# A change to a kernel

A Trainium2 kernel in Tile. Each change is traced through the code before it is run; then its result is given, and at the end why.

## The kernel

This version passes the check below. Parts that the changes do not touch are left out, as marked.

~~~python
import heapq
import itertools
import math
from contextlib import ExitStack
import concourse.bass as bass
import concourse.tile as tile
from concourse import mybir
from concourse._compat import with_exitstack
from concourse.masks import make_identity
F32 = mybir.dt.float32
F32R = mybir.dt.float32r
AF = mybir.ActivationFunctionType
ALU = mybir.AluOpType
AX = mybir.AxisListType
PSUM = bass.MemoryType.PSUM
DRAM = bass.MemoryType.DRAM
P = 128
T = 512
GROUP = 8
HEADS = 8
D = 32
QUAD = 4
KG = HEADS * D // P
EPS = 1e-5
def group_norm_scales(nc, small, psum, tag, stats, gmat, eps_t):
    out = []
    for k in range(stats.shape[1]):
        mv = small.tile([P, 2], F32, name="gn_mv")
        nc.vector.bn_aggr(mv, stats[:, k, :, :].rearrange("p a s -> p (a s)"))
        ps = psum.tile([P, T], F32, name="gn_mean_ps", tag=tag)
        nc.tensor.matmul(ps[:, 0:1], lhsT=gmat, rhs=mv[:, 0:1], start=True, stop=True)
        sc = small.tile([P, 2], F32, name="gn_sc", bufs=4)
        nc.vector.tensor_copy(sc[:, 0:1], ps[:, 0:1])
        d = small.tile([P, 1], F32, name="gn_d")
        nc.vector.tensor_sub(d, mv[:, 0:1], sc[:, 0:1])
        e = small.tile([P, 1], F32, name="gn_e")
        nc.vector.scalar_tensor_tensor(e, d, d, mv[:, 1:2], ALU.mult, ALU.add)
        ps2 = psum.tile([P, T], F32, name="gn_var_ps", tag=tag)
        nc.tensor.matmul(ps2[:, 0:1], lhsT=gmat, rhs=e, start=True, stop=True)
        sd = small.tile([P, 1], F32, name="gn_sd")
        nc.scalar.activation(sd, ps2[:, 0:1], AF.Sqrt, bias=eps_t)
        nc.vector.reciprocal(sc[:, 1:2], sd)
        out.append(sc)
    return out
class Slots:
    def __init__(self):
        self.now = 0
        self.waiting = []
    def start(self, slot, gen):
        self.waiting.append([slot, gen])
    def run(self):
        for entry in list(self.waiting):
            if entry[0] <= self.now:
                try:
                    entry[0] = self.now + (next(entry[1]) or 1)
                except StopIteration:
                    self.waiting.remove(entry)
        self.now += 1
class Ring:
    def __init__(self, pool, shape, name, bufs, dtype=F32, free=False):
        self.make = lambda: pool.tile(shape, dtype, name=name, tag=name, bufs=bufs)
        self.bufs, self.free = bufs, free
        self.asked = 0
        self.given = []
class Buf:
    def __init__(self, ring=None, parts=1, tile=None):
        self.ring, self.parts, self.tile = ring, parts, tile
        self.left, self.free, self.given = 0, 0.0, False
    def __getitem__(self, part):
        return (self, part)
class Plan:
    HANDOVER = 0.2
    TABLE = 1.3
    TABLES = {"exp": "natural_log_exp_and_others", "gelu": "gelu_and_others", "silu": "silu_and_others"}
    class Task:
        pass
    def __init__(self, nc):
        self.nc = nc
        self.tasks = []
        self.writer, self.readers = {}, {}
    @staticmethod
    def keys(items):
        for item in items:
            if isinstance(item, Buf):
                for part in range(item.parts):
                    yield item, part
            else:
                yield item
    def add(self, engine, due, cost, emit, reads=(), writes=(), tables=(), lands=0.0):
        if engine == "SP" and due < 32:
            cost = min(cost, 0.8)
        task = Plan.Task()
        task.engine, task.due, task.cost, task.emit = engine, due, cost, emit
        task.tables, task.lands, task.at = tables, lands, len(self.tasks)
        deps = set()
        reads, writes = list(self.keys(reads)), list(self.keys(writes))
        for key in reads:
            deps.add(self.writer.get(key))
        for key in writes:
            deps.add(self.writer.get(key))
            deps.update(self.readers.get(key, ()))
        for key in reads:
            self.readers.setdefault(key, []).append(task)
        for key in writes:
            self.writer[key], self.readers[key] = task, []
        deps -= {None, task}
        task.deps, task.behind = len(deps), []
        task.ready, task.start = 0.0, None
        for dep in deps:
            dep.behind.append(task)
        task.bufs = list({id(b): b for b, _ in reads + writes}.values())
        for buf in task.bufs:
            if buf.ring and not buf.left:
                buf.turn = buf.ring.asked
                buf.ring.asked += 1
            buf.left += 1
        self.tasks.append(task)
    def room(self, task, now):
        for buf in task.bufs:
            ring = buf.ring
            if not ring or buf.given:
                continue
            if not ring.free and len(ring.given) < buf.turn:
                return False
            if len(ring.given) >= ring.bufs:
                old = ring.given[-ring.bufs]
                if old.left or old.free > now:
                    return False
        return True
    def order(self):
        waiting = {}
        for task in self.tasks:
            waiting.setdefault(task.engine, [])
            if not task.deps:
                waiting[task.engine].append(task)
        free = dict.fromkeys(waiting, 0.0)
        times, now = [0.0], 0.0
        table = None
        out = []
        dues = sorted(self.tasks, key=lambda task: task.due)
        oldest = 0
        while len(out) < len(self.tasks):
            now = heapq.heappop(times)
            while times and times[0] <= now:
                heapq.heappop(times)
            for engine, tasks in waiting.items():
                if free[engine] > now:
                    continue
                while dues[oldest].start is not None and oldest + 1 < len(dues):
                    oldest += 1
                best = None
                for task in tasks:
                    if task.ready <= now and task.due <= dues[oldest].due + HORIZON:
                        rank = (task.due + (SWITCH if task.tables and table not in task.tables else 0), task.at)
                        if (best is None or rank < best[0]) and self.room(task, now):
                            best = rank, task
                if best is None:
                    continue
                task = best[1]
                tasks.remove(task)
                out.append(task)
                task.table = None
                end = now + task.cost
                if task.tables and table not in task.tables:
                    table = task.table = task.tables[0]
                    end += self.TABLE
                task.start = now
                free[engine] = end
                done = end + task.lands
                heapq.heappush(times, end)
                heapq.heappush(times, now)
                task.new = [buf for buf in task.bufs if buf.ring and not buf.given]
                for buf in task.new:
                    buf.ring.given.append(buf)
                    buf.given = True
                for buf in task.bufs:
                    buf.left -= 1
                    buf.free = max(buf.free, done + self.HANDOVER)
                    if not buf.left:
                        heapq.heappush(times, buf.free)
                for other in task.behind:
                    other.deps -= 1
                    other.ready = max(other.ready, done + (0 if other.engine == engine else self.HANDOVER))
                    if not other.deps:
                        waiting[other.engine].append(other)
                        heapq.heappush(times, other.ready)
        return out
    def issue(self):
        for task in self.order():
            if task.table:
                self.nc.scalar.preload_act_table_set(self.TABLES[task.table])
            for buf in task.new:
                buf.tile = buf.ring.make()
            task.emit()
SWITCH = 6
HORIZON = 24
QKV = 16
@with_exitstack
def mamba_stage(ctx, tc, xs, stats_out, consts, w, outs, scratch):
    nc = tc.nc
    ident, gmat, lnmat, eps_t = consts
    IMAGES = len(xs)
    C, L = xs[0].shape
    KC = C // P
    NT = L // T
    DI = w["conv_w"].shape[0]
    KD = DI // P
    R = w["W_dtT"].shape[0]
    NP = w["W_xpT"].shape[1]
    N = (NP - R) // 2
    HID = w["W1T"].shape[1]
    KH = HID // P
    TAPS = w["conv_w"].shape[2]
    HALO = TAPS - 1
    NQ = N // QUAD
    PQ = P // QUAD
    LOW = 64
    NS = LOW + NP
    wp = ctx.enter_context(tc.tile_pool(name="l0w", bufs=1))
    sb = ctx.enter_context(tc.tile_pool(name="l0s", bufs=2))
    dr = ctx.enter_context(tc.tile_pool(name="l0d", bufs=2, space=DRAM))
    ps = ctx.enter_context(tc.tile_pool(name="l0ps", bufs=2, space=PSUM))
    def ring(name, bufs, n=1, pool=None, rows=P, dtype=F32, free=False):
        return Ring(pool or sb, [rows, T] if n == 1 else [rows, n, T], name, bufs, dtype, free)
    mm = ring("mm", 3, pool=ps, free=True)
    r_yn, r_u, r_z = ring("yn", 3, KC), ring("u", KD + 1), ring("z", KD)
    r_xm = Ring(sb, [P, HALO + T], "xm", 3)
    r_tmp = ring("tmp", 3, free=True)
    r_lw, r_dt = ring("lw", 2), ring("dt", 2)
    r_dtr, r_dtur = ring("dt_rep", 4, 2), ring("dtu_rep", 4, 2)
    r_b, r_c = ring("b", NQ), ring("c", NQ)
    r_da0, r_da1 = ring("da0", 3), ring("da1", 2, pool=ps)
    r_bn, r_dbu1 = ring("bn", 2, pool=ps), ring("dbu1", 3)
    r_h, r_y = ring("h", 5, 2), ring("y", 1, pool=ps)
    r_proj, r_bc = ring("proj", 2), ring("bc", 1, rows=NP)
    r_hid, r_xb = ring("hid", 1, KH), ring("x_back", 1, KC)
    r_gn = Ring(sb, [P, 8], "gn", 2)
    plan = Plan(nc)
    add = plan.add
    def image_tile(x, t):
        return x.rearrange("(k p) l -> p k l", p=P)[:, :, bass.ts(t, T)]
    stats_in = [wp.tile([P, KC, NT, nc.vector.BN_STATS_DIM], F32, name=f"stats_in{b}") for b in range(IMAGES)]
    stats_bufs = [Buf(parts=KC * NT, tile=s) for s in stats_in + stats_out]
    def first(b, t, due):
        xt = Buf(r_h)
        load = lambda: nc.sync.dma_start(xt.tile, image_tile(xs[b], t))
        stats = lambda k: nc.vector.bn_stats(stats_in[b][:, k, t, :], xt.tile[:, k, :])
        if b == 0:
            xt.tile = r_h.make()
            load()
            for k in range(KC):
                stats(k)
            return
        add("SP", due, 0.8, load, [], [xt], lands=3.0)
        for k in range(KC):
            add("DVE", due, 0.7, lambda k=k: stats(k), [xt], [stats_bufs[b][k * NT + t]])
    with tc.manual_schedule():
        for t in range(NT):
            first(0, t, 0)
    def load_rows(name, src, k):
        t = wp.tile([P, k, src.shape[1]], F32, name=name)
        nc.sync.dma_start(t, src.rearrange("(k p) f -> p k f", p=P))
        return t
    def load_vec(name, src, k):
        t = wp.tile([P, k], F32, name=name)
        nc.sync.dma_start(t, src.rearrange("(k p) -> p k", p=P))
        return t
    gamma = load_vec("gamma", w["gamma"], KC)
    beta = load_vec("beta", w["beta"], KC)
    conv_w = wp.tile([P, KD, TAPS], F32, name="conv_w")
    nc.sync.dma_start(conv_w, w["conv_w"].rearrange("(k p) o t -> p k (o t)", p=P))
    conv_b = load_vec("conv_b", w["conv_b"], KD)
    w_in = load_rows("w_in", w["W_inT"], KC)
    w_xp = load_rows("w_xp", w["W_xpT"], KD)
    b_dt = load_vec("b_dt", w["b_dt"], KD)
    neg_a = wp.tile([P, KD, QUAD, NQ], F32, name="neg_a")
    nc.sync.dma_start(neg_a, w["A_log"].rearrange("p (k j q) -> p k j q", k=KD, j=QUAD))
    w_dt32 = r_yn.make()[:R, 0, :]
    nc.sync.dma_start(w_dt32, w["W_dtT"])
    pick32 = r_yn.make()[:NS, 0, :]
    nc.sync.dma_start(pick32, w["pick"])
    d_vec = load_vec("d_vec", w["D"], KD)
    perm = r_yn.make()[:, 0, 0:P]
    nc.sync.dma_start(perm, w["perm"])
    sum4 = wp.tile([P, PQ], F32, name="sum4")
    nc.sync.dma_start(sum4, w["sum4"])
    b_1 = load_vec("b_1", w["b1"], KH)
    b_2 = load_vec("b_2", w["b2"], KC)
    nc.scalar.activation(neg_a, neg_a, AF.Exp)
    nc.vector.tensor_scalar_mul(neg_a, neg_a, -1.0)
    diag_d = wp.tile([P, KD, P], F32, name="diag_d")
    for k in range(KD):
        nc.vector.tensor_scalar_mul(diag_d[:, k, :], perm, d_vec[:, k : k + 1])
    taps = wp.tile([P, KD, TAPS, P], F32, name="taps")
    for k in range(KD):
        for j in range(TAPS):
            nc.vector.tensor_scalar_mul(taps[:, k, j, :], ident, conv_w[:, k, j : j + 1])
    w_dt = wp.tile([NS, 2, DI], F32R, name="w_dt")
    nc.gpsimd.memset(w_dt.bitcast(F32), 0.0)
    pick = wp.tile([NS, NQ, P], F32R, name="pick")
    for row in (0, LOW):
        rows = slice(row, row + R)
        nc.vector.tensor_copy(w_dt[rows, 0, :], w_dt32)
        nc.vector.tensor_sub(w_dt[rows, 1, :], w_dt32, w_dt[rows, 0, :].bitcast(F32))
    nc.vector.tensor_copy(pick.rearrange("r q p -> r (q p)"), pick32)
    projs = [wp.tile([NS, T], F32R, name=f"proj{i}") for i in range(2)]
    for t in projs:
        nc.gpsimd.memset(t.bitcast(F32), 0.0)
    r_proj.make = itertools.cycle(projs).__next__
    w_out, w_1, w_2 = (
        wp.tile([P, k, C if name != "w_1" else HID], F32, name=name)
        for name, k in (("w_out", KD), ("w_1", KC), ("w_2", KH))
    )
    late_buf = Buf()
    def load_late():
        nc.sync.dma_start(b_qkv, w["qkv_b"].rearrange("(k p) -> p k", p=P))
        for tile_, name in ((w_out, "W_outT"), (w_1, "W1T"), (w_2, "W2T")):
            nc.sync.dma_start(tile_, w[name].rearrange("(k p) f -> p k f", p=P))
    state = wp.tile([P, IMAGES, KD, QUAD, NQ], F32, name="state")
    nc.vector.memset(state, 0.0)
    halo = wp.tile([P, IMAGES, KD, HALO], F32, name="halo")
    nc.vector.memset(halo, 0.0)
    state_buf = Buf(parts=IMAGES * KD * QUAD * NQ, tile=state)
    halo_buf = Buf(parts=IMAGES * KD, tile=halo)
    scales = wp.tile([P, IMAGES + 1, KC, 2], F32, name="scales")
    scales_buf = Buf(parts=(IMAGES + 1) * KC, tile=scales)
    stored = [Buf() for _ in range(IMAGES * NT)]
    b_qkv = wp.tile([P, 3 * KC], F32, name="b_qkv")
    def matmul(out, pairs):
        for i, (lhsT, rhs) in enumerate(pairs):
            nc.tensor.matmul(out, lhsT=lhsT, rhs=rhs, start=(i == 0), stop=(i == len(pairs) - 1))
    def group_norm(b, k, due):
        s = Buf(r_gn)
        p1, p2 = Buf(mm), Buf(mm)
        out = scales_buf[b * KC + k]
        def aggregate():
            nc.vector.bn_aggr(s.tile[:, 0:2], (stats_in + stats_out)[b][:, k, :, :].rearrange("p a s -> p (a s)"))
        def spread():
            nc.vector.tensor_copy(s.tile[:, 2:3], p1.tile[:, 0:1])
            nc.vector.tensor_sub(s.tile[:, 3:4], s.tile[:, 0:1], s.tile[:, 2:3])
            nc.vector.scalar_tensor_tensor(
                s.tile[:, 4:5], s.tile[:, 3:4], s.tile[:, 3:4], s.tile[:, 1:2], ALU.mult, ALU.add
            )
        def root():
            nc.scalar.activation(s.tile[:, 5:6], p2.tile[:, 0:1], AF.Ln, bias=eps_t)
            nc.scalar.activation(scales[:, b, k, 1:2], s.tile[:, 5:6], AF.Exp, scale=-0.5)
        def shift():
            nc.vector.scalar_tensor_tensor(
                scales[:, b, k, 0:1], s.tile[:, 2:3], -1.0, scales[:, b, k, 1:2], ALU.mult, ALU.mult
            )
        add("DVE", due, 0.4, aggregate, [stats_bufs[b][k * NT + t] for t in range(NT)], [s])
        add("PE", due, 0.4, lambda: matmul(p1.tile[:, 0:1], [(gmat, s.tile[:, 0:1])]), [s], [p1])
        add("DVE", due, 0.6, spread, [p1], [s])
        add("PE", due, 0.4, lambda: matmul(p2.tile[:, 0:1], [(gmat, s.tile[:, 4:5])]), [s], [p2])
        add("ACT", due, 0.6, root, [p2], [s, out], ("exp",))
        add("DVE", due, 0.2, shift, [s], [out])
    class Tile:
        pass
    tiles = [Tile() for _ in range(IMAGES * NT)]
    STEPS = KD * NQ * 2
    def front(i):
        b, t = divmod(i, NT)
        d = tiles[i]
        due = i * STEPS
        yn = d.yn = Buf(r_yn, KC)
        def norm(k):
            y = yn.tile[:, k, :]
            nc.scalar.activation(y, y, AF.Identity, bias=scales[:, b, k, 0:1], scale=scales[:, b, k, 1:2])
        add("SP", due - 46, 1.7, lambda: nc.sync.dma_start(yn.tile, image_tile(xs[b], t)), [], [yn], lands=3.3)
        for k in range(KC):
            add("ACT", due - 41, 0.75, lambda k=k: norm(k), [yn[k], scales_buf[b * KC + k]], [yn[k]])
        mean = Buf(mm)
        add("PE", due - 40, 1.8, lambda: matmul(mean.tile, [(lnmat, yn.tile[:, k, :]) for k in range(KC)]), [yn], [mean])
        sq = [Buf(r_tmp) for _ in range(KC)]
        var = Buf(mm)
        for k in range(KC):
            def centre(k=k):
                nc.vector.tensor_sub(yn.tile[:, k, :], yn.tile[:, k, :], mean.tile)
            add("DVE", due - 39, 0.7, centre, [mean], [yn[k]])
            square = lambda k=k: nc.scalar.activation(sq[k].tile, yn.tile[:, k, :], AF.Square)
            add("ACT", due - 38, 0.65, square, [yn[k]], [sq[k], var] if k == 0 else [sq[k]])
        def rstd():
            nc.scalar.activation(var.tile, var.tile, AF.Ln, bias=eps_t)
            nc.scalar.activation(var.tile, var.tile, AF.Exp, scale=-0.5)
        add("PE", due - 37, 1.9, lambda: matmul(var.tile, [(lnmat, s.tile) for s in sq]), sq, [var])
        add("ACT", due - 36, 1.25, rstd, [], [var], ("exp",))
        for k in range(KC):
            def scale(k=k):
                y = yn.tile[:, k, :]
                nc.vector.scalar_tensor_tensor(y, y, gamma[:, k : k + 1], var.tile, ALU.mult, ALU.mult)
            def shift(k=k):
                y = yn.tile[:, k, :]
                nc.scalar.activation(y, y, AF.Identity, bias=beta[:, k : k + 1])
            add("DVE", due - 35, 0.75, scale, [var], [yn[k]])
            add("ACT", due - 34, 0.75, shift, [], [yn[k]])
        d.u = [Buf(r_u) for _ in range(KD)]
        for k in range(KD):
            conv(d, b, k, due - 33 + 4 * k)
        pp, bc = Buf(mm), Buf(r_bc)
        proj = d.proj = Buf(r_proj)
        d.bc = Buf(parts=1)
        def project():
            matmul(pp.tile[:NP, :], [(w_xp[:, k, :], d.u[k].tile) for k in range(KD)])
        def halves():
            nc.vector.tensor_sub(proj.tile[LOW:NS, :], pp.tile[:NP, :], proj.tile[:NP, :].bitcast(F32))
        def store_bc():
            d.bc.tile = dr.tile([2 * N, T], F32, name="bc_dram")
            nc.sync.dma_start(d.bc.tile, bc.tile[R:NP, :])
        add("PE", due - 14, 3.6, project, d.u, [pp, proj, bc])
        add("ACT", due - 13, 0.6, lambda: nc.scalar.copy(proj.tile[:NP, :], pp.tile[:NP, :]), [pp], [proj])
        add("ACT", due - 13, 0.6, lambda: nc.scalar.copy(bc.tile, pp.tile[:NP, :]), [pp], [bc])
        add("SP", due - 12, 0.4, store_bc, [bc], [d.bc], lands=1.6)
        add("DVE", due - 12, 0.7, halves, [pp, proj], [proj])
        d.dt, d.dtu = [None] * KD, [None] * KD
        for k in range(KD):
            softplus(d, k, due - 12 + 3 * k + (4 if k else 0))
    def conv(d, b, k, due):
        px, pc, xm = Buf(mm), Buf(mm), Buf(r_xm, 2)
        h = halo_buf[b * KD + k]
        def project():
            matmul(px.tile, [(w_in[:, c, bass.ts(k, P)], d.yn.tile[:, c, :]) for c in range(KC)])
        def convolve():
            matmul(pc.tile, [(taps[:, k, j, :], xm.tile[:, j : j + T]) for j in range(TAPS)])
        def silu():
            nc.scalar.activation(d.u[k].tile, pc.tile, AF.Silu, bias=conv_b[:, k : k + 1])
        add("PE", due, 1.8, project, [d.yn], [px, xm])
        add("POOL", due, 0.2, lambda: nc.gpsimd.tensor_copy(xm.tile[:, 0:HALO], halo[:, b, k, :]), [h], [xm[0]])
        add("ACT", due + 1, 0.6, lambda: nc.scalar.copy(xm.tile[:, HALO:], px.tile), [px], [xm[1]])
        add("POOL", due + 2, 0.2, lambda: nc.gpsimd.tensor_copy(halo[:, b, k, :], xm.tile[:, T:]), [xm], [h])
        add("PE", due + 2, 3.6, convolve, [xm], [pc, d.u[k]])
        add("ACT", due + 4, 0.6, silu, [pc], [d.u[k]], ("silu",))
    def softplus(d, k, due):
        pd, dt, lw, w1 = Buf(mm), Buf(r_dt), Buf(r_lw), Buf(r_tmp)
        bias = b_dt[:, k : k + 1]
        d.dt[k], d.dtu[k] = Buf(), Buf()
        def exps():
            nc.scalar.activation(dt.tile, pd.tile, AF.Relu, bias=bias)
            nc.scalar.activation(pd.tile, pd.tile, AF.Abs, bias=bias)
            nc.scalar.activation(pd.tile, pd.tile, AF.Exp, scale=-1.0)
        def logs():
            nc.scalar.activation(lw.tile, pd.tile, AF.Ln, bias=1.0)
            nc.scalar.activation(w1.tile, pd.tile, AF.Identity, bias=1.0)
        def rest():
            nc.vector.scalar_tensor_tensor(w1.tile, w1.tile, -1.0, pd.tile, ALU.add, ALU.subtract)
        def store(buf, src, name):
            buf.tile = dr.tile([P, T], F32, name=name, bufs=2 * KD)
            nc.sync.dma_start(buf.tile, src.tile)
        add("PE", due, 0.8, lambda: matmul(pd.tile, [(w_dt[:, i, bass.ts(k, P)], d.proj.tile) for i in range(2)]), [d.proj], [pd, dt, lw])
        add("ACT", due + 1, 1.95, exps, [], [pd, dt], ("exp",))
        add("ACT", due + 1, 1.2, logs, [pd], [lw, w1], ("exp",))
        add("DVE", due + 2, 0.7, rest, [pd], [w1])
        add("POOL", due + 3, 1.27, lambda: nc.gpsimd.tensor_sub(lw.tile, lw.tile, w1.tile), [w1], [lw])
        add("POOL", due + 3, 1.27, lambda: nc.gpsimd.tensor_add(dt.tile, dt.tile, lw.tile), [lw], [dt])
        add("SP", due + 3.5, 0.9, lambda: store(d.dt[k], dt, "dt_dram"), [dt], [d.dt[k]], lands=2.0)
        add("POOL", due + 3.5, 1.27, lambda: nc.gpsimd.tensor_mul(lw.tile, dt.tile, d.u[k].tile), [dt, d.u[k]], [lw])
        add("SP", due + 4, 0.9, lambda: store(d.dtu[k], lw, "dtu_dram"), [lw], [d.dtu[k]], lands=2.0)
    def gate(d, k, due):
        pz, z = Buf(mm), Buf(r_z)
        d.z.append(z)
        def project():
            matmul(pz.tile, [(w_in[:, c, bass.ds(DI + k * P, P)], d.yn.tile[:, c, :]) for c in range(KC)])
        add("PE", due, 1.8, project, [d.yn], [pz, z])
        add("ACT", due + 1, 0.6, lambda: nc.scalar.activation(z.tile, pz.tile, AF.Silu), [pz], [z], ("silu",))
    def back(i):
        b, t = divmod(i, NT)
        d = tiles[i]
        due = (i + 1) * STEPS + 3
        yn = d.yn
        for m in range(KC):
            po = Buf(mm)
            def project(k, po=po, m=m):
                nc.tensor.matmul(
                    po.tile, lhsT=w_out[:, k, bass.ts(m, P)], rhs=d.z[k].tile, start=(k == 0), stop=(k == KD - 1)
                )
            for k in range(0, KD, 2):
                reads = d.z if k == 0 else d.z[k : k + 2]
                add("PE", due + 2 * m, 1.9, lambda k=k, project=project: (project(k), project(k + 1)), reads, [po])
            add(
                "DVE",
                due + 2 * m + 1,
                0.7,
                lambda m=m, po=po: nc.vector.tensor_add(yn.tile[:, m, :], yn.tile[:, m, :], po.tile),
                [po],
                [yn[m]],
            )
        hid = Buf(r_hid, KH)
        xt = Buf(r_xb, KC)
        add("SP", due + 6, 1.7, lambda: nc.sync.dma_start(xt.tile, image_tile(xs[b], t)), [], [xt], lands=3.3)
        for f in range(KH):
            ph = Buf(mm)
            def up(f=f, ph=ph):
                matmul(ph.tile, [(w_1[:, c, bass.ts(f, P)], yn.tile[:, c, :]) for c in range(KC)])
            def gelu(f=f, ph=ph):
                nc.scalar.activation(hid.tile[:, f, :], ph.tile, AF.Gelu, bias=b_1[:, f : f + 1])
            add("PE", due + 5 + 1.5 * f, 1.9, up, [yn], [ph, hid if f == 0 else hid[f]])
            add("ACT", due + 6 + 1.5 * f, 0.7, gelu, [ph], [hid[f]], ("gelu",))
        for m in range(KC):
            acc = Buf(mm)
            def down(f, acc=acc, m=m):
                if f == 0:
                    nc.tensor.matmul(acc.tile, lhsT=ident, rhs=yn.tile[:, m, :], start=True, stop=False)
                for f in (f, f + 1):
                    nc.tensor.matmul(
                        acc.tile, lhsT=w_2[:, f, bass.ts(m, P)], rhs=hid.tile[:, f, :], start=False, stop=(f == KH - 1)
                    )
            for f in range(0, KH, 2):
                reads = [hid, yn[m]] if f == 0 else [hid[f], hid[f + 1]]
                add("PE", due + 19 + 4 * m + f / 2, 2.7 if f == 0 else 1.8, lambda f=f, down=down: down(f), reads, [acc])
            def end(m=m, acc=acc):
                x = xt.tile[:, m, :]
                nc.vector.scalar_tensor_tensor(x, acc.tile, b_2[:, m : m + 1], x, ALU.add, ALU.add)
                nc.vector.bn_stats(stats_out[b][:, m, t, :], x)
            add("DVE", due + 24 + 4 * m, 1.45, end, [acc], [xt[m], stats_bufs[IMAGES + b][m * NT + t]])
        store = lambda: nc.sync.dma_start(image_tile(outs[b], t), xt.tile)
        add("SP", due + 29, 1.7, store, [xt], [stored[b * NT + t]], lands=3.3)
    def qkv(b, t, due):
        hid = Buf(r_hid, KH)
        halves = [hid[5], hid[6]]
        def flat(a, n):
            return hid.tile[:, a : a + n, :].rearrange("p a t -> p (a t)")
        def weights(c, at, n):
            return flat(0, 3)[:, c * 3 * C + at : c * 3 * C + at + n]
        def load_weights(c):
            nc.sync.dma_start(weights(c, 0, 3 * C), w["qkv_wT"][c * P : (c + 1) * P, :])
        def load():
            nc.sync.dma_start(hid.tile[:, 3:5, :], image_tile(outs[b], t))
        def norm(k):
            x = hid.tile[:, 3 + k, :]
            sc = scales[:, IMAGES + b, k, :]
            nc.scalar.activation(x, x, AF.Identity, bias=sc[:, 0:1], scale=sc[:, 1:2])
        add("SP", due, 1.7, load, [stored[b * NT + t]], [hid], lands=3.3)
        for c in range(KC):
            w_parts = [hid[0]] if c == 0 else [hid[1], hid[2]]
            add("SP", due + 1 + c, 1.3, lambda c=c: load_weights(c), [], w_parts, lands=3.0)
        for k in range(KC):
            add("ACT", due + 2, 0.75, lambda k=k: norm(k), [hid[3 + k], scales_buf[(IMAGES + b) * KC + k]], [hid[3 + k]])
        for n, (i, m) in enumerate(((1, 0), (1, 1), (0, 0), (0, 1))):
            pm = Buf(mm)
            def project(i=i, m=m, pm=pm):
                matmul(pm.tile, [(weights(c, i * C + m * P, P), hid.tile[:, 3 + c, :]) for c in range(KC)])
            def high(i=i, m=m, pm=pm):
                bias = b_qkv[:, i * KC + m : i * KC + m + 1]
                nc.scalar.activation(hid.tile[:, 5, :].bitcast(F32R), pm.tile, AF.Identity, bias=bias)
            def low(i=i, m=m, pm=pm):
                bias = b_qkv[:, i * KC + m : i * KC + m + 1]
                nc.vector.scalar_tensor_tensor(
                    hid.tile[:, 6, :].bitcast(F32R), pm.tile, bias, hid.tile[:, 5, :], ALU.add, ALU.subtract
                )
            def store(i=i, m=m):
                nc.sync.dma_start(
                    scratch.qk[b * KG + m, i, t].rearrange("s c h t -> (c h) s t"), hid.tile[:, 5:7, :]
                )
# ... lines 553 to 555 left out
            add("DVE", at + 1, 0.7, low, [pm, hid[5]], [hid[6]])
            add("SP", at + 1.5, 1.7, store, halves, [], lands=3.3)
        for j in range(0, T // P, 2):
            pv = Buf(mm)
            def project(j=j, pv=pv):
                for n in range(2):
                    rows = bass.ts(j + n, P)
                    matmul(pv.tile[:, bass.ts(n, C)], [(hid.tile[:, 3 + c, rows], weights(c, 2 * C, C)) for c in range(KC)])
            def store(j=j):
                for g in range(KG):
                    cs = t * (T // P) + j
                    nc.sync.dma_start(
                        scratch.v[b * KG + g, :, cs : cs + 2, :],
                        hid.tile[:, 7, :].rearrange("p (n g c) -> p g n c", n=2, g=KG)[:, g],
                    )
            at = due + 4 + 2.2 * j
            add("PE", at, 1.8, project, [hid[k] for k in range(5)], [pv, hid[7]])
            add("ACT", at + 0.5, 0.7, lambda pv=pv: nc.scalar.copy(hid.tile[:, 7, :], pv.tile), [pv], [hid[7]])
            add("SP", at + 1, 1.0, store, [hid[7]], [], lands=2.5)
    class Step:
        pass
    steps = {}
    def where(g):
        i, r = divmod(g, STEPS)
        k, r = divmod(r, NQ * 2)
        return i, k, r // 2, r % 2 * 2
    def pooled(g):
        return g % 4 != 3
    def load_rep(g, name, src, ring_):
        i, k, _, quarter = where(g)
        rep = Buf(ring_, 2)
        def load():
            rows = src.tile.rearrange("(c j) t -> c (j t)", j=QUAD)[:, quarter * T : (quarter + 2) * T]
            nc.sync.dma_start(rep.tile, rows.unsqueeze(1).to_broadcast([PQ, QUAD, 2 * T]))
        add("SP", g - 7, 1.7, load, [src], [rep], lands=3.3)
        return rep
    def load_row(g, ring_, at):
        i, _, qd, _ = where(g)
        row = Buf(ring_)
        def load():
            src = tiles[i].bc.tile[at + qd * QUAD : at + (qd + 1) * QUAD, :]
            nc.sync.dma_start(row.tile, src.partition_broadcast(PQ))
        add("SP", g - 5, 0.9, load, [tiles[i].bc], [row], lands=3.0)
        return row
    def step(g):
# ... lines 601 to 607 left out
        if k == 0 and quarter == 0:
            d.b.append(load_row(g, r_b, 0))
            d.c.append(load_row(g, r_c, N))
        dt, dtu, rows_b, rows_c = d.dt_rep[quarter], d.dtu_rep[quarter], d.b[qd], d.c[qd]
        states = [((b * KD + k) * QUAD + quarter + j) * NQ + qd for j in range(2)]
# ... lines 613 to 615 left out
        def decay(j):
            scale = neg_a[:, k, quarter + j, qd : qd + 1]
            nc.scalar.activation(da[j].tile, dt.tile[:, j, :], AF.Exp, scale=scale)
        def broadcast_b():
            matmul(bn.tile, [(pick[:, qd, :], d.proj.tile)])
        def times_b(engine, out, j, rows):
            engine.tensor_mul(out.tile, dtu.tile[:, j, :], rows.tile)
        def scan(j):
            dbu = dbu1 if j else bn
            initial = state[:, b, k, quarter + j, qd : qd + 1]
            nc.vector.tensor_tensor_scan(h.tile[:, j, :], da[j].tile, dbu.tile, initial, ALU.mult, ALU.add)
        def keep():
            nc.scalar.copy(state[:, b, k, quarter : quarter + 2, qd : qd + 1], h.tile[:, :, T - 1 : T])
        def times_c():
            nc.gpsimd.tensor_tensor(h.tile, h.tile, rows_c.tile.unsqueeze(1).to_broadcast([P, 2, T]), ALU.mult)
# ... lines 631 to 633 left out
        if pooled(g):
            add("POOL", g - 6, 1.27, lambda: times_b(nc.gpsimd, dbu1, 1, rows_b), [dtu[1], rows_b], [dbu1])
        else:
            add("DVE", g, 0.7, lambda: times_b(nc.vector, dbu1, 1, bn), [dtu[1], bn], [dbu1])
        add("DVE", g, 0.7, lambda: times_b(nc.vector, bn, 0, bn), [dtu[0]], [bn])
# ... lines 639 to 648 left out
        def add_up():
            if qd == 0:
                nc.tensor.matmul(y.tile, lhsT=diag_d[:, k, :], rhs=d.u[k].tile, start=True, stop=False)
            for j in range(QUAD):
                nc.tensor.matmul(
                    y.tile[j * PQ : (j + 1) * PQ, :],
                    lhsT=sum4,
                    rhs=pair[j // 2].h.tile[:, j % 2, :],
                    start=False,
                    stop=(qd == NQ - 1),
                )
        add("PE", g - 3, 1.9 if qd == 0 else 1.1, add_up, [s.h for s in pair] + ([d.u[k]] if qd == 0 else []), [y])
        if qd == NQ - 1:
            add("DVE", g + 2.5, 0.7, lambda: nc.vector.tensor_mul(d.z[k].tile, y.tile, d.z[k].tile), [y], [d.z[k]])
    for b in range(IMAGES):
        for t in range(NT if b else 0):
            first(b, t, -24)
    for b in range(IMAGES):
        for k in range(KC):
            group_norm(b, k, -12 if b else -48)
    add("SP", -20, 2.4, load_late, [], [late_buf], lands=12.0)
    front(0)
    for i, d in enumerate(tiles):
# ... lines 672 to 687 left out
class Scratch:
    def __init__(self, pool, groups, L):
        self.qk = pool.tile([groups, 2, L // T, 2, D, 4, T], F32, name="qk_dram")
        self.v = pool.tile([groups, P, L // P, P], F32, name="v_dram")
        self.x = pool.tile([groups, P, L], F32, name="x_dram")
    def image(self, b):
        return self.x[b * KG : (b + 1) * KG].rearrange("g c t -> (g c) t")
def load_stack(nc, dst, src, which):
    src = src.rearrange("s c h t -> s c (h t)")
    dst = dst.rearrange("p h t -> p (h t)").bitcast(F32)
    for i in range(2):
        if which:
            nc.sync.dma_start(dst[2 * i * D : 2 * (i + 1) * D, :], src.rearrange("s c x -> (s c) x"))
        else:
            for j in range(2):
                nc.sync.dma_start(dst[(2 * i + j) * D : (2 * i + j + 1) * D, :], src[i])
@with_exitstack
def attention_block(ctx, tc, b, stats, consts, w, out, scratch, range_t, prepared):
    nc = tc.nc
    ident, gmat, _, eps_t = consts
    C, L = out.shape
    KC = C // P
    NT = L // T
    NC = L // P
    SCALE = 1.0 / math.sqrt(D)
    x = scratch.image(b)
    wp = ctx.enter_context(tc.tile_pool(name=f"l1w{b}", bufs=1))
    ps_s = ctx.enter_context(tc.tile_pool(name=f"l1pss{b}", bufs=3, space=PSUM))
    ps_2 = ctx.enter_context(tc.tile_pool(name=f"l1ps2{b}", bufs=1, space=PSUM))
    ps_o = ctx.enter_context(tc.tile_pool(name=f"l1pso{b}", bufs=1, space=PSUM))
    b_qkv = wp.tile([P, 3 * KC], F32, name="b_qkv")
    nc.sync.dma_start(b_qkv, w["qkv_b"].rearrange("(k p) -> p k", p=P))
    ones = wp.tile([P, D], F32, name="ones")
    nc.gpsimd.memset(ones, 1.0)
    v = wp.tile([P, NC, C], F32, name="v")
    p2 = ctx.enter_context(tc.tile_pool(name=f"l1p2{b}", bufs=2))
    kp = ctx.enter_context(tc.tile_pool(name=f"l1k{b}", bufs=NT))
    ep = ctx.enter_context(tc.tile_pool(name=f"l1e{b}", bufs=5))
    ec = ctx.enter_context(tc.tile_pool(name=f"l1c{b}", bufs=2))
    keys = {}
    queries = {}
    def load_keys(g, t):
        k = keys[g, t] = (kq if g and t == 0 else kp).tile([P, 4, T], F32R, name="k")
        load_stack(nc, k, scratch.qk[b * KG + g, 1, t], 1)
    def load_queries(i):
        if i < KG * NT:
            g, t = divmod(i, NT)
            q = queries[i] = p2.tile([P, 4, T], F32R, name="q")
            load_stack(nc, q, scratch.qk[b * KG + g, 0, t], 0)
    def s_tile():
        return ps_s.tile([P, 2, T], F32, name="s", tag="s")
    def prepare():
        with tc.tile_pool(name=f"l1p{b}", bufs=2) as pp:
            w_qkv = pp.tile([P, KC, 3 * C], F32, name="w_qkv", bufs=1)
# ... lines 742 to 744 left out
            def load_x(t):
                if t < NT:
                    xn[t] = pp.tile([P, KC, T], F32, name="xn")
                    nc.sync.dma_start(xn[t], x.rearrange("(k p) l -> p k l", p=P)[:, :, bass.ts(t, T)])
            def normalise(t):
                for c in range(KC):
                    nc.vector.tensor_scalar(
                        xn[t][:, c, :], xn[t][:, c, :], gn[c][:, 0:1], gn[c][:, 1:2], ALU.subtract, ALU.mult
                    )
            def project(t, i):
# ... lines 755 to 764 left out
                halves = pp.tile([P, 2, KC, T], F32R, name="halves")
# ... lines 766 to 803 left out
    def load_prepared():
        def load_values(g, t):
            cs = bass.ts(t, T // P)
            nc.sync.dma_start(v[:, cs, g * P : (g + 1) * P], scratch.v[b * KG + g, :, cs, :])
        with tc.manual_schedule():
            load_queries(0)
            for t in range(NT):
                load_keys(0, t)
                load_values(0, t)
            for g in range(1, KG):
                for t in range(NT):
                    load_values(g, t)
    load_prepared() if prepared else prepare()
    p1 = ctx.enter_context(tc.tile_pool(name=f"l1p1{b}", bufs=1))
    p3 = ctx.enter_context(tc.tile_pool(name=f"l1p3{b}", bufs=2))
    kq = ctx.enter_context(tc.tile_pool(name=f"l1kq{b}", bufs=1))
    class Slot:
        pass
    S = KG * NT * NC
    SHARED = [c for c in range(8, NC) if c % 8 in (0, 2, 4, 5, 6)]
    todo = {}
    tiles = {}
    side = Slots()
    def logits(s, half):
# ... lines 828 to 835 left out
        for j in range(2):
            h = 2 * half + j
            nc.tensor.matmul(
                ps[:, j, :], lhsT=keys[i // NT, kt][:, h, kj : kj + P], rhs=queries[i][:, h, :], start=True, stop=True
            )
        todo[s].s.append(ps)
    def exponentials(s, half):
        if half == 0 and s % NC < NC - 1:
            k = place(s % NC)
            first = s % NC == 0 or k == 1 and s % NC > 1
            todo[s].chunk = (todo.pop("chunk", None) or chunk()) if first else todo[s - 1].chunk
            e = todo[s].chunk[:, k // 2, :, :, k % 2]
        else:
            e = ep.tile([P, 2, T], F32, name="e")
        nc.scalar.activation(e, todo[s].s[half], AF.Exp, scale=SCALE)
        todo[s].e.append(e)
    def place(c):
        return c if c < 4 else 1 + (c - 4) % 3
    def chunk():
        return ec.tile([P, 2, 2, T, 2], F32, name="chunk")
    def sum_chunk(s, out):
        terms = todo[s].chunk.rearrange("p q h t k -> p (h t) q k")
        nc.vector.tensor_reduce(out, terms, AX.XY, ALU.add)
    def values(s):
        i, c = divmod(s, NC)
        g = i // NT
        if c == 0:
            tiles[i].po = ps_o.tile([P, T], F32, name="po")
# ... lines 864 to 871 left out
    def add_up(s):
# ... lines 873 to 875 left out
        if c == NC - 2:
            tile_.acc = p1.tile([P, 3, T], F32, name="acc_sb")
# ... lines 878 to 881 left out
        if c == 0:
            tile_.acc_p = p3.tile([P, 2, T], F32, name="acc_p")
# ... lines 884 to 888 left out
        elif c in SHARED:
            if c == SHARED[0]:
                tile_.acc_2 = ps_2.tile([P, T], F32, name="acc_2", tag="a2")
                nc.vector.tensor_copy(tile_.acc_2, eb[:, 0, :])
            else:
                nc.vector.tensor_add(tile_.acc_2, tile_.acc_2, eb[:, 0, :])
            nc.gpsimd.tensor_add(acc_p[:, 1, :], acc_p[:, 1, :], eb[:, 1, :])
        else:
            nc.gpsimd.tensor_add(acc_p, acc_p, eb)
    def finish(i):
# ... lines 899 to 901 left out
        po = p1.tile([P, T], F32, name="po_sb")
# ... lines 903 to 906 left out
        res = p3.tile([P, T], F32, name="res")
        nc.sync.dma_start(res, x[g * P : (g + 1) * P, cols])
        yield 3
        ps = ps_2.tile([P, T], F32, name="sums_ps", tag="a2")
        for h in range(4):
            part = acc[:, h, :] if h < 3 else d.acc_p[:, 1, :]
            nc.tensor.matmul(ps[h * D : (h + 1) * D, :], lhsT=ones, rhs=part, start=True, stop=True)
        yield
        sums = p1.tile([P, T], F32, name="sums")
        nc.vector.tensor_copy(sums, ps)
        yield
        at = b * KG * NT + i
        nc.vector.tensor_reduce(range_t[:, 0, at : at + 1], sums, AX.X, ALU.max)
        yield 2
        r = p1.tile([P, T], F32, name="r")
# ... lines 922 to 957 left out
def out_of_range(ctx, tc, range_t):
    nc = tc.nc
    pool = ctx.enter_context(tc.tile_pool(name="range", bufs=1))
    ps = ctx.enter_context(tc.tile_pool(name="range_ps", bufs=1, space=PSUM))
    all_rows = pool.tile([P, 1], F32, name="all_rows")
    nc.vector.memset(all_rows, 1.0)
    top = pool.tile([P, 2], F32, name="range_top")
    nc.vector.tensor_reduce(top, range_t, AX.X, ALU.max)
    bad = pool.tile([P, 2], F32, name="range_bad")
    nc.vector.tensor_scalar(bad, top, 1e25, None, ALU.is_gt)
    count = ps.tile([1, 2], F32, name="range_count")
    nc.tensor.matmul(count, lhsT=all_rows, rhs=bad, start=True, stop=True)
    flag = pool.tile([1, 1], F32, name="range_flag")
    nc.vector.tensor_reduce(flag, count, AX.X, ALU.max)
    nc.vector.tensor_scalar_min(flag, flag, 1.0)
    flag_i = pool.tile([1, 1], mybir.dt.int32, name="range_flag_i")
# ... lines 974 to 976 left out
def attention_any_range(ctx, tc, consts, w, out, scratch):
# ... lines 978 to 980 left out
    B, C, _ = out.shape
    NT = L // T
    NC = L // P
    SCALE = 1.0 / math.sqrt(D)
    out = out.rearrange("b (g c) t -> (b g) c t", c=P)
    p1 = ctx.enter_context(tc.tile_pool(name="g1", bufs=1))
    p2 = ctx.enter_context(tc.tile_pool(name="g2", bufs=2))
    ps = ctx.enter_context(tc.tile_pool(name="gps", bufs=2, space=PSUM))
    bv = p1.tile([P, B, KG], F32, name="g_bv")
    for b in range(B):
        nc.sync.dma_start(bv[:, b, :], w["qkv_b"][2 * C : 3 * C].rearrange("(g c) -> c g", c=P))
    ones = p1.tile([P, D], F32, name="g_ones")
    nc.vector.memset(ones, 1.0)
    with tc.For_i(0, groups, 1) as g:
        k = p1.tile([P, NT, 4, T], F32R, name="g_k")
        for t in range(NT):
            load_stack(nc, k[:, t], scratch.qk[bass.ds(g, 1), 1, t].rearrange("o s c h t -> (o s) c h t"), 1)
        v = p1.tile([P, NC, P], F32, name="g_v")
        nc.sync.dma_start(v, scratch.v[bass.ds(g, 1)].rearrange("o p s c -> (o p) s c"))
        bias = p1.tile([P, 1], F32, name="g_bias")
        nc.vector.tensor_copy(bias, bv.rearrange("p b g -> p (b g)")[:, bass.ds(g, 1)])
        with tc.For_i(0, NT, 1) as t:
            q = p1.tile([P, 4, T], F32R, name="g_q")
            load_stack(nc, q, scratch.qk[bass.ds(g, 1), 0, bass.ds(t, 1)].rearrange("o n s c h t -> (o n s) c h t"), 0)
            o = p1.tile([P, T], F32, name="g_o")
            x = p1.tile([P, T], F32, name="g_x")
            nc.sync.dma_start(x, scratch.x[bass.ds(g, 1), :, bass.ds(t * T, T)].rearrange("o c t -> (o c) t"))
            for h in range(4):
                def logits(c):
                    s = ps.tile([P, T], F32, name="g_s")
                    nc.tensor.matmul(s, lhsT=k[:, c * P // T, h, c * P % T : c * P % T + P], rhs=q[:, h, :], start=True, stop=True)
                    return s
                top = p1.tile([P, T], F32, name="g_top")
# ... lines 1014 to 1016 left out
                high = ps.tile([P, T], F32, name="g_high")
                for i in range(T // P):
                    tr = ps.tile([P, P], F32, name="g_tr")
                    nc.tensor.transpose(tr, top[:, bass.ts(i, P)], ident)
                    col = p2.tile([P, 1], F32, name="g_col")
                    nc.vector.tensor_reduce(col, tr, AX.X, ALU.max)
                    wide = p2.tile([P, P], F32, name="g_wide")
                    nc.vector.tensor_copy(wide, col.to_broadcast([P, P]))
                    nc.tensor.matmul(high[:, bass.ts(i, P)], lhsT=wide, rhs=ident, start=True, stop=True)
                nc.vector.tensor_copy(top, high)
                po = ps.tile([2 * D, T], F32, name="g_po", bufs=1)
                for c in range(NC):
                    e = p2.tile([P, T], F32, name="g_e")
# ... lines 1030 to 1035 left out
                r = p2.tile([D, T], F32, name="g_r")
# ... lines 1037 to 1041 left out
def conv_preact_kernel(ctx: ExitStack, tc: tile.TileContext, x: bass.AP, w: dict, out: bass.AP):
    nc = tc.nc
    B, C, L = x.shape
    KC = C // P
    NT = L // T
    const = ctx.enter_context(tc.tile_pool(name="const", bufs=1))
    ident = const.tile([P, P], F32, name="ident")
    make_identity(nc, ident)
    gmat = const.tile([P, P], F32, name="gmat")
    nc.sync.dma_start(gmat, w["group_mean"])
    lnmat = const.tile([P, P], F32, name="lnmat")
    nc.vector.memset(lnmat, 1.0 / C)
    eps_t = const.tile([P, 1], F32, name="eps_t")
    nc.vector.memset(eps_t, EPS)
    consts = (ident, gmat, lnmat, eps_t)
    scratch = Scratch(ctx.enter_context(tc.tile_pool(name="scratch", bufs=1, space=DRAM)), B * KG, L)
    range_t = const.tile([P, 2, B * KG * NT], F32, name="range_t")
    stats1 = [const.tile([P, KC, NT, nc.vector.BN_STATS_DIM], F32, name=f"stats1{b}") for b in range(B)]
# ... lines 1060 to 1065 left out
def kernel(**inputs):
    import concourse.bacc as bacc
    import numpy as np
    from concourse.bass_utils import run_bass_kernel_spmd
    given = {n: np.asarray(a) for n, a in inputs.items()}
    B, C, H, W = given["x"].shape
    arrays = {"x": given["x"].reshape(B, C, H * W)}
    for name in ("gamma", "beta", "conv_w", "conv_b", "b_dt", "D", "b1", "b2"):
        arrays[name] = given[f"L0_conv_{name}"]
    for name in ("W_in", "W_xp", "W_dt", "W_out", "W1", "W2"):
        arrays[f"{name}T"] = given[f"L0_conv_{name}"].T
    arrays["qkv_wT"] = given["L1_conv_qkv_w"].T
    arrays["qkv_b"] = given["L1_conv_qkv_b"]
    qkv = np.arange(3 * C).reshape(3 * KG, 4, D)
    qkv[: 2 * KG] = qkv[: 2 * KG].transpose(0, 2, 1).reshape(2 * KG, 4, D)
    for name in ("qkv_wT", "qkv_b"):
        arrays[name] = arrays[name][..., qkv.reshape(-1)]
    arrays["group_mean"] = np.kron(np.eye(P // GROUP), np.ones((GROUP, GROUP))).astype(np.float32) / GROUP
    A_log = given["L0_conv_A_log"]
    R, (DI, N) = given["L0_conv_W_dt"].shape[1], A_log.shape
    arrays["A_log"] = A_log.reshape(-1, P // QUAD, QUAD, N // QUAD, QUAD).transpose(1, 4, 0, 2, 3).reshape(P, -1)
    arrays["sum4"] = np.kron(np.eye(P // QUAD), np.ones((QUAD, 1))).astype(np.float32)
# ... lines 1088 to 1098 left out
    aps = {
        n: nc.dram_tensor(f"in_{n}", a.shape, mybir.dt.from_np(a.dtype), kind="ExternalInput").ap()
        for n, a in arrays.items()
    }
    out = nc.dram_tensor("out", (B, C, H * W), F32, kind="ExternalOutput").ap()
# ... lines 1104 to 1108 left out
~~~

## The check

Each version is built for the chip and then run in the instruction-level simulator with its race detector on. The run must end, and the outputs must be finite and agree with the reference within bounds. A version can fail by a data race, a semaphore race, a deadlock, NaN or inf, wrong values, a read of memory that it has not written, or a refusal by the build. The simulator fills memory that was never written with NaN and refuses most reads of bytes that still belong to an earlier tile. Tile gives a tile its slot at its first write; tiles of one tag take their slots in the order in which the code first writes them, while other ready work may be reordered; a deadlock over slots is found when the kernel is built.

## Change 1, to the kernel above

~~~diff
--- before.py
+++ after.py
@@ -257,6 +257,8 @@
     with tc.manual_schedule():
         for t in range(NT):
             first(0, t, 0)
+        first_yn = Buf(parts=KC, tile=r_yn.make())
+        nc.sync.dma_start(first_yn.tile, image_tile(xs[0], 0))
     def load_rows(name, src, k):
         t = wp.tile([P, k, src.shape[1]], F32, name=name)
         nc.sync.dma_start(t, src.rearrange("(k p) f -> p k f", p=P))
@@ -362,11 +364,12 @@
         b, t = divmod(i, NT)
         d = tiles[i]
         due = i * STEPS
-        yn = d.yn = Buf(r_yn, KC)
+        yn = d.yn = Buf(r_yn, KC) if i else first_yn
         def norm(k):
             y = yn.tile[:, k, :]
             nc.scalar.activation(y, y, AF.Identity, bias=scales[:, b, k, 0:1], scale=scales[:, b, k, 1:2])
-        add("SP", due - 46, 1.7, lambda: nc.sync.dma_start(yn.tile, image_tile(xs[b], t)), [], [yn], lands=3.3)
+        if i:
+            add("SP", due - 46, 1.7, lambda: nc.sync.dma_start(yn.tile, image_tile(xs[b], t)), [], [yn], lands=3.3)
         for k in range(KC):
             add("ACT", due - 41, 0.75, lambda k=k: norm(k), [yn[k], scales_buf[b * KC + k]], [yn[k]])
         mean = Buf(mm)
~~~

### Trace

1. The diff, in order.
 - Hunk 1, inside the first `tc.manual_schedule()`: `r_yn.make()` creates one extra tile of tag `yn`, wrapped in a `Buf` with no ring. An SP DMA fills it with image 0, tile 0.
 - Hunk 2: `front(0)` takes `first_yn` instead of `Buf(r_yn, KC)`.
 - Hunk 2: the planned SP load stays only for `i` of 1 and above.

2. Is the new operand sound? `first_yn.tile` is `[P, KC, T]` F32 in SBUF, and `image_tile(xs[0], 0)` has the same shape. The DMA writes every byte before `norm(k)` reads it, and Tile orders that pair. The planner sees no writer for `first_yn`, but later `norm`, `centre`, `scale` and `shift` tasks list `yn[k]` in their writes, so their order stands. Data and legality are fine.

3. Late binding: `norm` and the remaining closures read `yn.tile` at emit. `first_yn.tile` is already set. In `add`, `if buf.ring and not buf.left` skips a ringless Buf, as do `room` and `task.new`. No `None` is met.

4. Slots of tag `yn`. `r_yn = ring("yn", 3, KC)` gives three slots. Direct makes were three: `w_dt32`, `pick32`, `perm`. Now the order of first writes is `first_yn`, `w_dt32`, `pick32`, `perm`: four tiles. Can `perm` get a slot?
 - `first_yn` lives until `back(0)`, which reads `d.z`. That comes from `y`, built with `diag_d`, which is computed from `perm`. If `perm` had to take `first_yn`'s slot, the cycle would be closed at once.
 - If it may take any freed slot, `w_dt32` is read only by the `w_dt` copy and subtract, neither of which needs `perm`. This part is outside manual scheduling, so those may move ahead. The start can then get through. This place alone does not settle the matter.

5. Does the planner know that `first_yn` holds a slot? `room` checks `len(ring.given) >= ring.bufs` and then `ring.given[-ring.bufs]`. `given` grows only from `task.new`, and `first_yn` has no ring. The tiles `yn1`, `yn2`, `yn3` get turns 0, 1, 2. At `yn3`'s load `given` has length 2, below 3, so room is True with nothing asked of `first_yn`. Before the change `yn0` stood in `given`, and `yn3` waited for `old.left` of `yn0` to be 0. Physically `first_yn`, `yn1`, `yn2` fill all three slots, so `yn3` needs the release of one of them.

6. Is `yn3`'s load emitted before the last use of `first_yn`? `STEPS = KD * NQ * 2`. The dimensions are not printed as numbers; KD 4 and NQ 4 fit the due offsets, giving 32.
 - `yn3` load: due 3*32 - 46 = 50, no dependencies.
 - `back(0)`: due 35; the `down` task for m=1, f=0 reads `yn.tile[:, 1, :]` at due 35 + 19 + 4 = 58, on PE.
 - With HORIZON 24 the load is eligible once the oldest unissued due is 26, the `down` not before 34. The load also has no chain behind it, while `down` waits for all the z, up and gelu work. The load therefore comes out first.
 - `yn1` is used by `back(1)`, 32 later still, and `yn2` later again, so neither frees a slot sooner.

7. Could the load simply wait harmlessly on SP? Behind it on the same queue stand `load_rep` tasks at `g - 7`. Steps g around 45 to 60 need them for `dt_rep` and `dtu_rep`, with only four buffers in each ring, so they cannot all have been issued ahead. PE executes `add_up` for those steps, at `g - 3`, ahead of the `down` of due 58. Chain: `yn3` load waits for the release of `first_yn`; that waits for `down` on PE; PE waits behind `add_up`, which waits for scans; the scans wait for SP loads behind the `yn3` load. The ring closes.
 - Parts of `step`, and the lines issuing the plan, are left out; the printed `load_rep`, `add_up` and `room` carry the argument.

8. Other places: SP gains one early DMA before the weight loads, and drops one planned load. DMA completion order does not matter, because consumers wait on Tile's semaphores. No SBUF growth occurs: the tag keeps three slots.

9. Weighing: values and access ordering hold. The fault is slot accounting: a fourth early `yn` tile (possible cycle at `perm`), then an uncounted long-lived holder at `yn3`. The forecast is a cycle over slots found when the kernel is built.

Verdict before the run: it deadlocks (chance of passing: 5 in 100).

### Result

The version deadlocked.

~~~text
DeadlockException: Deadlock detected!
Tile yn_1272 (needed by I-1273, InstDMACopy from kernel.py::372) is waiting for a slot of tag 'yn' (without tag= or offset=, a tile's tag is its name) of pool 'l0s' (bufs=3); all of that tag's slots are held by yn_124, yn_263, yn_487.
Tile mm_1442 (needed by I-1443, InstMatmult from kernel.py::333) is waiting for a slot of tag 'mm' (without tag= or offset=, a tile's tag is its name) of pool 'l0ps' (bufs=3); all of that tag's slots are held by mm_1403, mm_1419, mm_1426.
If the tiles on a line above must be live at the same time, raise bufs= for their tag or give some of them another tag.
  line 1107, in kernel: with tile.TileContext(nc) as tc:
~~~

## Trying a fix

Steps 5 to 7 found it: yn_1272 fits the fourth image tile, and holders yn_124, yn_263, yn_487 fit `first_yn` and the next two; mm_1442 is stuck on PE. The repair must enter `first_yn` in `r_yn.given` with its ring, so `room` waits for its last use.

~~~diff
--- before.py
+++ after.py
@@ -258,5 +258,7 @@
         for t in range(NT):
             first(0, t, 0)
-        first_yn = Buf(parts=KC, tile=r_yn.make())
+        first_yn = Buf(r_yn, KC, r_yn.make())
+        first_yn.given = True
+        r_yn.given.append(first_yn)
         nc.sync.dma_start(first_yn.tile, image_tile(xs[0], 0))
     def load_rows(name, src, k):
~~~

The first `add` in `front(0)` gives `first_yn` turn 0, and `given` already has length 1, so the next tile's turn 1 fits. The fourth tile now meets `given[-3]`, which is `first_yn`, and waits until its `left` is 0. `given = True` prevents a second make. The early tile at `perm` remains a risk, as does the shifted order without the planned first load, but the last build apparently got past `perm`. Slot counts and SBUF stay unchanged. Chance of passing: 90 in 100.

The patched version passed the check.

The run confirms that counting `first_yn` in the ring's record removes the build's deadlock and that the early tile at `perm` is no bar; the patched version was not run on a chip. It does not show the exact chain through left-out lines. The patch cures the fault. It gives up no part of the change: the early load stays, and the fourth tile again waits for the first one's last planned use.

## Why change 1 failed

The deciding rule is in the printed `room`: it asks about an older holder only when `len(ring.given) >= ring.bufs`, and `given` records only what is entered there. Tile counts real slots whether or not the planner recorded them. Before the change `front(0)` made its tile through `Buf(r_yn, KC)`, so `issue` made no tile that `room` had not cleared against that holder.

On a chip. The build stops while the instructions are being ordered, so no program exists and nothing reaches a chip.

The trace in hindsight. The cause was reached, and step 5 decided it. Step 6's dues recount correctly (96 - 46 = 50; 35 + 19 + 4 = 58), given `STEPS` 32, which was inferred from unprinted dimensions. Step 7's chain through `load_rep` and `add_up` leaned on left-out parts of `step`. The message confirms a stuck `yn` load but names an `mm` matmul on the PE side, a ring the trace did not mention, so that exact chain remains likely only. The open doubt in step 4 about `perm` is settled: the patched version still makes four early `yn` tiles and passes.

To carry over. When a change takes a tile from a ring by hand, ahead of a planner that keeps its own record of slots, check that the record counts the tile for as long as later planned tasks use it, and recount the record at the first tile that must reuse a slot.
